# A change to a kernel

A Trainium2 kernel in raw Bass. Each change is traced through the code before it is run; then its result is given, and at the end why.

## The kernel

This version passes the check below. Parts that the changes do not touch are left out, as marked.

~~~python
import concourse.bass as bass
from concourse import mybir
from contextlib import ExitStack
BATCH, FEATURES, D = 2048, 27, 128
SMALL_VOCAB = 1000
ONEHOT_TABLES = 9
HALF, TILE = 256, 128
HALVES = BATCH // HALF
FIRST, LAST = 0, HALVES - 1
PAD = 32
GROUP = 4
J = HALF // GROUP
PG = FEATURES - 1
PAIRS = FEATURES * PG // 2
CHUNK_AT = (0, 120, 231, 351)
CHUNKS = tuple(b - a for a, b in zip(CHUNK_AT, CHUNK_AT[1:]))
CHUNK = max(CHUNKS)
H1, H2 = 512, 256
HIGH, LOW = 0, 1
def is_half(i, h):
    return isinstance(i, int) and i == h
def slots(vocabs):
    onehot = [f for f in range(FEATURES) if vocabs[f] == SMALL_VOCAB][:ONEHOT_TABLES]
    gathered = [f for f in range(FEATURES) if f not in onehot]
    return gathered, onehot
def pair_rows(order):
    rows = []
    for f in range(1, FEATURES):
        for g in range(f):
            a, b = max(order[f], order[g]), min(order[f], order[g])
            rows.append(D + a * (a - 1) // 2 + b)
    return rows
def pair_reads():
    reads = []
    for n in range(PG):
        at = n * (n + 1) // 2
        c = [at < edge for edge in CHUNK_AT[1:]].index(True)
        cuts = (0, 16, n + 1) if n + 1 in (17, 19, 23) else (0, n + 1)
        for a, b in zip(cuts, cuts[1:]):
            reads.append((n, c, at - CHUNK_AT[c] + a, a, b))
    return reads
def dlrm_tower(nc, bottom, ids, ids_onehot, tables, w_bottom_a, w_pairs, w_bottom_b, b1, w2, b2, w3, scratch, out):
    fp32, fp32r, i32 = mybir.dt.float32, mybir.dt.float32r, mybir.dt.int32
    ALU = mybir.AluOpType
    ACT = mybir.ActivationFunctionType
    gathered, onehot = slots([t.shape[0] for t in tables])
    NG, NO = len(gathered), len(onehot)
    VB = 8
    VP = SMALL_VOCAB // VB
    VP_A = VP // 16 * 16
    FQ = 4
    TQ = (NG + FQ - 1) // FQ
    RAWS = 5
    units = [tuple(range(q, min(q + 2, NO))) for q in range(0, NO, 2)]
    parts = [(n, q, v0) for n, unit in enumerate(units) for q in range(len(unit)) for v0 in range(2)]
    ID_SLOTS = 3
    HOT_SLOTS = 6
    assert len(units) == 5 and len(parts) % HOT_SLOTS == 0 and TQ == 5 and VP <= 128
    plan = ([("hot", 0), ("hot", 1), ("tile", 0, 0), ("hot", 2), ("tile", 0, 1), ("hot", 3), ("tile", 0, 2), ("hot", 4),
             ("tile", 0, 3), ("tile", 0, 4)] + [("tile", 1, u) for u in range(TQ)])
    BUILDS = len(plan)
    BUILD_BANKS, GRAM_BANKS = 2, 4
    banks = [use[1] % BUILD_BANKS if use[0] == "hot" else
             BUILD_BANKS + use[2] % GRAM_BANKS if use[1] == 0 else (use[2] + len(units)) % BUILD_BANKS for use in plan]
    def bank_slots(u):
        return range(u * FQ, min((u + 1) * FQ, NG))
    def nth(*use):
        return plan.index(use)
    HOTS = len(parts)
    HOTS_INSIDE = HOTS - len(units)
    def parts_of(n):
        return [a for a in range(HOTS) if parts[a][0] == n]
    def ends_unit(a):
        return a == parts_of(parts[a][0])[-1]
    def inside_before(a):
        return len([b for b in range(a) if not ends_unit(b)])
    GB = 8
    GU = TILE // GROUP // GB
    GRAMS = 2 * GU
    GC = GROUP * PG
    GR = (GROUP - 1) * PAD + PG
    RB = 4
    RG = (PG + RB - 1) // RB
    M1, M2 = H1 // 128, H2 // 128
    reads = pair_reads()
    CHUNK_READS = [len([r for r in reads if r[1] == c]) for c in range(3)]
    DENSE = M1 + M2 + 1
    TAIL = RG + 3
    def use_1(i, m):
        return (TAIL if is_half(i, LAST) else 0) + m
    def use_2(i, m):
        return use_1(i, M1 + m)
    def use_y(i):
        return use_1(i, M1 + M2)
    ctx = ExitStack()
    with ctx:
        def sb(name, shape, dt):
            return ctx.enter_context(nc.sbuf_tensor(name, shape, dt))
        def sem(name):
            return ctx.enter_context(nc.semaphore(name))
        KIB = 1024
# ... lines 102 to 104 left out
        weight_arena = sb("weight_arena", [128, 14 * KIB // 4], fp32)
        def in_arena(name, shape, dt, at):
            return nc.alloc_sbuf_tensor_at(name, shape, dt, offset=arena_at + at)
        def in_weight_arena(name, shape, dt, at):
            return nc.alloc_sbuf_tensor_at(name, shape, dt, offset=weight_arena_at + at)
        raw = in_arena("raw", [128, RAWS, VB * D], fp32, 0)
        gram = in_arena("gram", [GR, PG, J], fp32, 0)
        pairX = in_arena("pairX", [CHUNK, 3, HALF], fp32, 13 * KIB // 2)
        packed = in_arena("packed", [J, GROUP, PAIRS], fp32, 19 * KIB // 2)
        h2 = in_arena("h2", [128, M2, HALF], fp32, 15 * KIB)
        y = in_arena("y", [1, HALF], fp32, 17 * KIB)
        w1p_raw = in_weight_arena("w1p_raw", [CHUNK, 3, H1], fp32, 0)
        w1b_raw = in_weight_arena("w1b_raw", [128, H1], fp32, 6 * KIB)
        w2_raw = in_weight_arena("w2_raw", [128, M1, H2], fp32, 8 * KIB)
        w1b_more = in_weight_arena("w1b_more", [128, H1], fp32, 12 * KIB)
        pairT = in_weight_arena("pairT", [CHUNK, 2, 3, HALF], fp32r, 0)
        h1 = in_weight_arena("h1", [128, 2, M1, HALF], fp32r, 6 * KIB)
        embT = sb("embT", [128, HALF, PAD], fp32)
        rows = sb("rows", [128, 2, NG * D], fp32)
        idx = sb("idx", [128, BATCH // TILE, FEATURES], i32)
        table = sb("table", [128, NO, 2, VB * D], fp32r)
        id_raw = sb("id_raw", [128, ID_SLOTS, 2, HALF], i32)
        hot = sb("hot", [128, HOT_SLOTS, VB // 2, HALF], fp32r)
        vocab_i = sb("vocab_i", [128, VB], i32)
        vocab = sb("vocab", [128, VB], fp32)
# ... lines 130 to 138 left out
        ps_build = [ctx.enter_context(nc.psum_tensor(f"ps_build{i}", [128, 512], fp32)) for i in range(BUILD_BANKS)]
        ps_gram = [ctx.enter_context(nc.psum_tensor(f"ps_gram{i}", [128, 1024], fp32)) for i in range(2)]
        ps_dense = [ctx.enter_context(nc.psum_tensor(f"ps_dense{i}", [128, 512], fp32)) for i in range(2)]
# ... lines 142 to 148 left out
        gram_out = sem("gram_out")
        pairs_in = [sem(f"pairs_in{c}") for c in range(3)]
        pad_set = sem("pad_set")
# ... lines 152 to 161 left out
        emb_done = sem("emb_done")
        grammed = sem("grammed")
        gram_dve = sem("gram_dve")
        gram_act = sem("gram_act")
# ... lines 166 to 173 left out
        dense_act = sem("dense_act")
        pack_dve = sem("pack_dve")
        pack_act = sem("pack_act")
        dve_step = sem("dve_step")
        out_done = sem("out_done")
        WEIGHT_LOADS = 7
        LAYER1_STEPS = [(0, (0,)), (1, (1, 2)), (2, (3, 4)), (3, ())]
        def gram_pieces(t, u, k):
            rows_k = slice(PAD * k, min(PAD * (k + 1), GR))
            src = ps_gram[u % 2][rows_k, :].rearrange("p (h c) -> p h c", h=2)
            src = src[:, :, 0:GB // 2 * GC].rearrange("p h (g c) -> p c h g", g=GB // 2)[:, k * PG:(k + 1) * PG]
            j = (t * GU + u) * GB
            dst = gram[rows_k, :, j:j + GB].rearrange("p f (h g) -> p f h g", h=2)
            return dst, src
        gram_banks = [b[:, h * 512:(h + 1) * 512] for b in ps_gram for h in (0, 1)]
        all_banks = ps_dense + gram_banks + ps_build
        def build_at(s):
            return (ps_build + gram_banks)[banks[s]]
        def dense_at(i, w):
            ring = all_banks if is_half(i, LAST) else ps_dense
            return ring[w % len(ring)]
        def pack_pieces(u):
            for n in range(u * RB, min((u + 1) * RB, PG)):
                f = n + 1
                at = f * (f - 1) // 2
                src = dense_at(LAST, u)[0:J, (n % RB) * 128:(n % RB + 1) * 128]
                yield packed[0:J, :, at:at + f], src.rearrange("p (k g) -> p k g", k=GROUP)[:, :, 0:f]
        block = ctx.enter_context(nc.Block())
        @block.sync
        def _(sp):
            def load_idx(s, t0, t1):
                src = ids.rearrange("(t p) f -> p t f", p=TILE)
                sp.dma_start(idx[:, t0:t1, :], src[:, t0:t1, :]).then_inc(idx_in[s], 16)
            def load_ids(at, n):
                unit = units[n]
                src = ids_onehot[unit[0]:unit[-1] + 1, bass.ds(at, HALF)]
                s = n % ID_SLOTS
                sp.dma_start(id_raw[:, s, 0:len(unit), :],
                             src.unsqueeze(0).broadcast_to([128, len(unit), HALF])).then_inc(id_in[s], 16)
            def load_bottom(at):
                sp.dma_start(bot[:, :], bottom[:, bass.ds(at, HALF)]).then_inc(bot_in, 16)
            def load_table(q):
                src = tables[onehot[q]].rearrange("(p v) d -> p (v d)", v=VB)
                sp.dma_start(raw[0:VP_A, q % RAWS, :], src[0:VP_A, :]).then_inc(raw_in[q % RAWS], 16)
                sp.dma_start(raw[VP_A:VP, q % RAWS, :], src[VP_A:VP, :]).then_inc(raw_in[q % RAWS], 16)
            def store(i, at):
                sp.wait_ge(dense_act, (M2 + 1) * (i + 1))
                sp.sem_inc(loads_begun, 1)
                sp.dma_start(out[bass.ds(at, HALF), :].rearrange("b o -> o b"), y[:, :]).then_inc(out_done, 16)
            def next_ids(i, m, at, n):
                sp.wait_ge(hot_made, HOTS * i + parts_of(m)[-1] + 1)
                sp.sem_inc(loads_begun, 1)
                load_ids(at, n)
            def next_bottom(i, at):
                sp.wait_ge(bot_low, i)
                sp.sem_inc(loads_begun, 1)
                load_bottom(at)
            def write_gram(i):
                sp.wait_ge(gram_dve, GRAMS * (i + 1))
                sp.wait_ge(gram_act, GRAMS * (i + 1))
                sp.sem_inc(loads_begun, 1)
                for a, b in ((0, 96), (96, GR)):
                    sp.dma_start(scratch[a:b, :], gram[a:b, :, :].rearrange("p n j -> p (n j)")).then_inc(gram_out, 16)
            def read_pairs(i, some):
                if 0 in some:
                    sp.wait_ge(gram_out, 32 * (i + 1))
                    sp.sem_inc(loads_begun, 1)
                src = scratch.rearrange("(k r) (n j) -> r k n j", k=GROUP, n=PG)
                for s in some:
                    n, c, p, a, b = reads[s]
                    sp.dma_start(pairX[p:p + b - a, c, :].rearrange("p (k j) -> p k j", k=GROUP),
                                 src[a:b, :, n, :]).then_inc(pairs_in[c], 16)
            def half(i, at, more=True):
                next_ids(i, 0, at, 3)
                write_gram(i - 1)
                next_ids(i, 1, at, 4)
                read_pairs(i - 1, range(len(reads)))
                if more:
                    next_ids(i, 2, at + HALF, 2)
                next_bottom(i, at)
                if more:
                    next_ids(i, 3, at + HALF, 0)
                    next_ids(i, 4, at + HALF, 1)
                store(i - 1, at - HALF)
            load_idx(0, 0, 1)
            load_ids(0, 0)
            load_table(0)
            load_ids(0, 1)
            load_table(1)
            load_table(2)
# ... lines 264 to 267 left out
            for q in range(RAWS, NO):
                sp.wait_ge(table_low, q - RAWS + 1)
                sp.sem_inc(loads_begun, 1)
                load_table(q)
                if q == 6:
                    next_ids(0, 0, 0, 3)
            next_ids(0, 1, 0, 4)
            load_bottom(0)
            next_ids(0, 2, HALF, 2)
            next_ids(0, 3, HALF, 0)
            next_ids(0, 4, HALF, 1)
            half(1, HALF)
            with sp.Fori(2, LAST) as i:
                half(i, sp.snap(i * HALF))
            half(LAST, LAST * HALF, False)
            store(LAST, LAST * HALF)
            sp.wait_ge(out_done, 16 * HALVES)
        @block.gpsimd
        def _(pool):
# ... lines 287 to 291 left out
            def gather(i, t):
                for u in range(TQ):
                    if i > 0:
                        pool.wait_ge(built, BUILDS * (i - 1) + nth("tile", t, u) + 1)
                    pool.sem_inc(gathers_begun, 1)
                    for s in bank_slots(u):
                        f = gathered[s]
                        nc.gpsimd.indirect_dma_start(
                            rows[:, t, s * D:(s + 1) * D], None, tables[f],
                            bass.IndirectOffsetOnAxis(idx[:, 2 * i + t, f:f + 1], 0)).then_inc(rows_in[t][u], 16)
# ... lines 302 to 309 left out
        def _(dve):
            def low_part(dst, whole, high):
                return nc.vector.tensor_tensor(dst, whole, high.bitcast(fp32), ALU.subtract)
            def split_table(q):
                dve.wait_ge(table_high, q + 1)
                low_part(table[0:VP, q, LOW, :], raw[0:VP, q % RAWS, :], table[0:VP, q, HIGH, :]).then_inc(table_low, 1)
            def make_hot(i, a):
                n, q, v0 = parts[a]
                if q == v0 == 0:
                    s = n % ID_SLOTS
                    per_half = len(range(s, len(units), ID_SLOTS))
                    dve.wait_ge(id_in[s], 16 * (per_half * i + n // ID_SLOTS + 1))
                if a >= HOT_SLOTS or not is_half(i, FIRST):
                    h, used = (i, a - HOT_SLOTS) if a >= HOT_SLOTS else (i - 1, a - HOT_SLOTS + HOTS)
                    if ends_unit(used):
                        dve.wait_ge(built, BUILDS * h + nth("hot", parts[used][0]) + 1)
                    else:
                        dve.wait_ge(hot_used, HOTS_INSIDE * h + inside_before(used) + 1)
                for v in range(VB // 2):
                    row = v0 * VB // 2 + v
                    last = nc.vector.tensor_scalar(hot[0:VP, a % HOT_SLOTS, v, :], id_raw[0:VP, n % ID_SLOTS, q, :],
                                                   vocab[0:VP, row:row + 1], None, ALU.is_equal)
                last.then_inc(hot_made, 1)
            def empty_gram(i, t, u):
                if t == u == 0 and not is_half(i, FIRST):
                    dve.wait_ge(gram_out, 32 * i)
                dve.wait_ge(grammed, GRAMS * i + t * GU + u + 1)
                for k in (0, 1):
                    last = nc.vector.tensor_copy(*gram_pieces(t, u, k))
                last.then_inc(gram_dve, 1)
            def bottom_low(i):
                dve.wait_ge(bot_high, i + 1)
                low_part(botT[:, LOW, :], bot[:, :], botT[:, HIGH, :]).then_inc(bot_low, 1)
            def pairs_low(i, c):
                n = CHUNKS[c]
                dve.wait_ge(pair_high, 3 * i + c + 1)
                whole = dense_at(i, RG + c)[0:n, 0:HALF] if is_half(i, LAST) else pairX[0:n, c, :]
                low_part(pairT[0:n, LOW, c, :], whole, pairT[0:n, HIGH, c, :]).then_inc(pair_low, 1)
            def layer1_low(i, m):
                dve.wait_ge(h1_high, M1 * i + m + 1)
                low_part(h1[:, LOW, m, :], dense_at(i, use_1(i, m))[:, 0:HALF], h1[:, HIGH, m, :]).then_inc(dense_dve, 1)
            def add_w1b():
                dve.wait_ge(weights_in, 16 * WEIGHT_LOADS)
                nc.vector.tensor_tensor(w1b_raw[:, :], w1b_raw[:, :], w1b_more[:, :], ALU.add).then_inc(w1b_added, 1)
            def split_weights():
                dve.wait_ge(weights_high, 1)
                low_part(w1p[:, LOW, :, :], w1p_raw[:, :, :], w1p[:, HIGH, :, :]).then_inc(weights_low, 1)
                dve.wait_ge(weights_high, 2)
                low_part(w1b[:, LOW, :], w1b_raw[:, :], w1b[:, HIGH, :]).then_inc(weights_low, 1)
                dve.wait_ge(weights_high, 3)
                low_part(w2s[:, LOW, :, :], w2_raw[:, :, :], w2s[:, HIGH, :, :]).then_inc(weights_low, 1)
            def half(i, more=True):
                for a in range(HOT_SLOTS, HOTS):
                    make_hot(i, a)
                    if a == HOT_SLOTS + 1:
                        bottom_low(i - 1)
                    if is_half(i, FIRST + 1) and a == HOTS - 4:
                        add_w1b()
                if is_half(i, FIRST + 1):
                    split_weights()
                for u in range(GU):
                    empty_gram(i, 0, u)
                    if u < 3:
                        pairs_low(i - 1, u)
                for m in range(M1):
                    layer1_low(i - 1, m)
                    if more and m < 2:
                        make_hot(i + 1, m)
                for u in range(GU):
                    empty_gram(i, 1, u)
                    if more:
                        make_hot(i + 1, 2 + u)
            nc.vector.memset(embT[:, :, FEATURES:PAD], 0.0).then_inc(pad_set, 1)
            dve.wait_ge(consts_made, 1)
            nc.vector.tensor_copy(vocab[:, :], vocab_i[:, :]).then_inc(dve_step, 1)
            dve.wait_ge(dve_step, 1)
            for n, unit in enumerate(units):
                for a in parts_of(n):
                    make_hot(FIRST, a)
                for q in unit:
                    split_table(q)
            for n in range(GRAMS):
                empty_gram(FIRST, n // GU, n % GU)
                if n >= 2:
                    make_hot(1, n - 2)
            half(1)
            with dve.Fori(2, LAST) as i:
                half(i)
            half(LAST, False)
            bottom_low(LAST)
            for u in range(0, RG, 2):
                dve.wait_ge(densed, DENSE * LAST + u + 1)
                for dst, src in pack_pieces(u):
                    last = nc.vector.tensor_copy(dst, src)
                last.then_inc(pack_dve, 1)
            for c in range(3):
                pairs_low(LAST, c)
# ... lines 407 to 409 left out
        def _(act):
            def load_weights():
                for dst, src in ((w1b_raw[:, :], w_bottom_a), (w1b_more[:, :], w_bottom_b),
                                 (w1p_raw[:, :, :], w_pairs.rearrange("(c p) h -> p c h", c=3)),
                                 (w2_raw[:, :, :], w2.rearrange("(c p) h -> p c h", p=128)),
                                 (w3s[:, :], w3), (b1s[:, :], b1), (b2s[:, :], b2)):
                    act.dma_start(dst, src).then_inc(weights_in, 16)
            def split_table(q):
                act.wait_ge(raw_in[q % RAWS], 32 * (q // RAWS + 1))
                nc.scalar.copy(table[0:VP, q, HIGH, :], raw[0:VP, q % RAWS, :]).then_inc(table_high, 1)
            def split_weights(n):
                if n == 1:
                    act.wait_ge(weights_in, 16 * WEIGHT_LOADS)
                    nc.scalar.copy(w1p[:, HIGH, :, :], w1p_raw[:, :, :]).then_inc(weights_high, 1)
                if n == 3:
                    act.wait_ge(w1b_added, 1)
                    nc.scalar.copy(w1b[:, HIGH, :], w1b_raw[:, :]).then_inc(weights_high, 1)
                if n == 4:
                    nc.scalar.copy(w2s[:, HIGH, :, :], w2_raw[:, :, :]).then_inc(weights_high, 1)
                    act.wait_ge(weights_low, 3)
            def emb_hot(i, p):
                s = nth("hot", p)
                act.wait_ge(built, BUILDS * i + s + 1)
                n = len(units[p])
                src = build_at(s)[:, 0:n * HALF].rearrange("p (q b) -> p b q", q=n)
                f = NG + units[p][0]
                nc.scalar.copy(embT[:, :, f:f + n], src).then_inc(emb_done, 1)
            def emb_tile(i, t, u):
                s = nth("tile", t, u)
                n = len(bank_slots(u))
                act.wait_ge(built, BUILDS * i + s + 1)
                src = build_at(s)[:, 0:n * 128].rearrange("p (f b) -> p b f", f=n)
                nc.scalar.copy(embT[:, t * TILE:(t + 1) * TILE, u * FQ:u * FQ + n], src).then_inc(emb_done, 1)
            def empty_gram(i, t, u):
                if t == u == 0 and not is_half(i, FIRST):
                    act.wait_ge(gram_out, 32 * i)
                act.wait_ge(grammed, GRAMS * i + t * GU + u + 1)
                for k in (2, 3):
                    last = nc.scalar.copy(*gram_pieces(t, u, k))
                last.then_inc(gram_act, 1)
            def bottom_high(i):
                act.wait_ge(bot_in, 16 * (i + 1))
                nc.scalar.copy(botT[:, HIGH, :], bot[:, :]).then_inc(bot_high, 1)
            def pairs_high(i, c):
                n = CHUNKS[c]
                if is_half(i, LAST):
                    act.wait_ge(densed, DENSE * i + RG + c + 1)
                    whole = dense_at(i, RG + c)[0:n, 0:HALF]
                else:
                    act.wait_ge(pairs_in[c], 16 * CHUNK_READS[c] * (i + 1))
                    whole = pairX[0:n, c, :]
                nc.scalar.copy(pairT[0:n, HIGH, c, :], whole).then_inc(pair_high, 1)
            def layer1(i, m):
                w = use_1(i, m)
                act.wait_ge(densed, DENSE * i + w + 1)
                bank = dense_at(i, w)[:, 0:HALF]
                nc.scalar.activation(bank, bank, ACT.Relu, bias=b1s[:, m:m + 1]).then_inc(relu_done, 1)
                act.wait_ge(relu_done, M1 * i + m + 1)
                nc.scalar.copy(h1[:, HIGH, m, :], bank).then_inc(h1_high, 1)
            def layer2(i, m):
                w = use_2(i, m)
                act.wait_ge(densed, DENSE * i + w + 1)
                nc.scalar.activation(h2[:, m, :], dense_at(i, w)[:, 0:HALF], ACT.Relu,
                                     bias=b2s[:, m:m + 1]).then_inc(dense_act, 1)
            def layer3(i):
                w = use_y(i)
                act.wait_ge(densed, DENSE * i + w + 1)
                if not is_half(i, FIRST):
                    act.wait_ge(out_done, 16 * i)
                nc.scalar.copy(y[:, :].rearrange("p (j k) -> p k j", k=GROUP),
                               dense_at(i, w)[0:1, 0:HALF].rearrange("p (k j) -> p k j", k=GROUP)).then_inc(dense_act, 1)
            def features(i, dense=None):
                for use in plan[0:BUILDS - TQ]:
                    if use[0] == "hot":
                        emb_hot(i, use[1])
                        if is_half(i, FIRST + 1):
                            split_weights(use[1])
                    else:
                        emb_tile(i, use[1], use[2])
                    if use == ("hot", 0) and dense is not None:
                        bottom_high(dense)
            def first_tile(i, dense=None):
                for u in range(GU):
                    empty_gram(i, 0, u)
                    if dense is not None and u < 3:
                        pairs_high(dense, u)
            def second_rows(i, dense=None):
                for m, lookups in LAYER1_STEPS:
                    if dense is not None:
                        layer1(dense, m)
                    for u in lookups:
                        emb_tile(i, 1, u)
            def second_tile(i, dense=None):
                for u in range(GU):
                    empty_gram(i, 1, u)
                    if dense is not None and u < M2:
                        layer2(dense, u)
                    if dense is not None and u == M2:
                        layer3(dense)
            def half(i, dense):
                features(i, dense)
                first_tile(i, dense)
                second_rows(i, dense)
                second_tile(i, dense)
# ... lines 514 to 519 left out
            emb_tile(FIRST, 0, 0)
            split_table(6)
            split_table(7)
            emb_hot(FIRST, 2)
            emb_tile(FIRST, 0, 1)
            split_table(8)
            load_weights()
            emb_hot(FIRST, 3)
            emb_tile(FIRST, 0, 2)
            emb_hot(FIRST, 4)
            emb_tile(FIRST, 0, 3)
            emb_tile(FIRST, 0, 4)
            first_tile(FIRST)
# ... lines 533 to 539 left out
            for u in range(1, RG, 2):
                act.wait_ge(densed, DENSE * LAST + u + 1)
                for dst, src in pack_pieces(u):
                    last = nc.scalar.copy(dst, src)
                last.then_inc(pack_act, 1)
            for c in range(3):
                pairs_high(LAST, c)
# ... lines 547 to 552 left out
        def _(pe):
            def build_bank(i, s):
                same = [n for n in range(BUILDS) if banks[n] == banks[s]]
                if s > same[0]:
                    pe.wait_ge(emb_done, BUILDS * i + same[same.index(s) - 1] + 1)
                elif not is_half(i, FIRST):
                    pe.wait_ge(emb_done, BUILDS * (i - 1) + same[-1] + 1)
                    if banks[s] >= BUILD_BANKS:
                        pe.wait_ge(gram_dve, GRAMS * i)
                        pe.wait_ge(gram_act, GRAMS * i)
                return build_at(s)
            def dense_bank(i, w):
                if is_half(i, LAST):
                    freed = w - len(all_banks)
                    if w == 0:
                        pe.wait_ge(dense_act, (M2 + 1) * i)
                    if 0 <= freed < RG:
                        pe.wait_ge(pack_act if freed % 2 else pack_dve, freed // 2 + 1)
                    elif RG <= freed < TAIL:
                        pe.wait_ge(pair_low, 3 * i + freed - RG + 1)
                elif w < 2:
                    if not is_half(i, FIRST):
                        pe.wait_ge(dense_act, (M2 + 1) * i - w)
                elif w < 2 + M1:
                    pe.wait_ge(dense_dve, M1 * i + w - 1)
                else:
                    pe.wait_ge(dense_act, (M2 + 1) * i + 1)
                return dense_at(i, w)
            def onehot_unit(i, n):
                s = nth("hot", n)
                bank = build_bank(i, s)
                for a in parts_of(n):
# ... lines 585 to 588 left out
                    for v in range(VB // 2):
                        row = (v0 * VB // 2 + v) * D
                        for bits in (HIGH, LOW):
                            last = nc.tensor.matmul(bank[:, q * HALF:(q + 1) * HALF],
                                                    table[0:VP, units[n][q], bits, row:row + D],
                                                    hot[0:VP, a % HOT_SLOTS, v, :], start=(v0 == v == bits == 0),
                                                    stop=(v0 == 1 and v == VB // 2 - 1 and bits == LOW))
                    last.then_inc(built if ends_unit(a) else hot_used, 1)
            def transpose_tile(i, t, u):
                pe.wait_ge(rows_in[t][u], 16 * len(bank_slots(u)) * (i + 1))
                bank = build_bank(i, nth("tile", t, u))
                for f, s in enumerate(bank_slots(u)):
                    last = nc.tensor.transpose(bank[:, f * 128:(f + 1) * 128], rows[:, t, s * D:(s + 1) * D], ident[:, :])
                last.then_inc(built, 1)
            def pair_products(i, t, u, banks):
                v = t * GU + u
                if 0 in banks:
                    if u == 0:
                        pe.wait_ge(emb_done, BUILDS * i + nth("tile", t, TQ - 1) + 1)
                    if v >= 2:
                        pe.wait_ge(gram_dve, GRAMS * i + v - 1)
                        pe.wait_ge(gram_act, GRAMS * i + v - 1)
                for b in banks:
                    for g in range(GB // 2):
                        at = t * TILE + (u * GB + b * GB // 2 + g) * GROUP
                        c = b * 512 + g * GC
                        last = nc.tensor.matmul(ps_gram[u % 2][0:GR, c:c + GC],
                                                embT[:, at:at + GROUP, :].rearrange("p k g -> p (k g)")[:, 0:GR],
                                                embT[:, at:at + GROUP, 1:FEATURES], start=True, stop=True)
                if 1 in banks:
                    last.then_inc(grammed, 1)
            def split_product(bank, w, x, first=False, end=False):
                for m, (a, b) in enumerate(((HIGH, HIGH), (HIGH, LOW), (LOW, HIGH))):
                    last = nc.tensor.matmul(bank, w(a), x(b), start=(first and m == 0), stop=(end and m == 2))
                return last
            def layer1_bottom(i, m):
                if m == 0:
                    pe.wait_ge(bot_low, i + 1)
                if m == 0 and is_half(i, FIRST):
                    pe.wait_ge(weights_low, 3)
                split_product(dense_bank(i, use_1(i, m))[:, 0:HALF], lambda a: w1b[:, a, m * 128:(m + 1) * 128],
                              lambda b: botT[:, b, :], first=True)
            def layer1_pairs(i, m):
                for c in range(3):
                    n = CHUNKS[c]
                    if m == 0:
                        pe.wait_ge(pair_low, 3 * i + c + 1)
                    last = split_product(dense_at(i, use_1(i, m))[:, 0:HALF],
                                         lambda a: w1p[0:n, a, c, m * 128:(m + 1) * 128],
                                         lambda b: pairT[0:n, b, c, :], end=(c == 2))
                last.then_inc(densed, 1)
            def layer2(i, m, chunks=range(M1)):
                w = use_2(i, m)
                bank = dense_bank(i, w) if 0 in chunks else dense_at(i, w)
                cols = slice(m * 128, (m + 1) * 128)
                for c in chunks:
                    if m == 0:
                        pe.wait_ge(dense_dve, M1 * i + c + 1)
                    last = split_product(bank[:, 0:HALF], lambda a: w2s[:, a, c, cols], lambda b: h1[:, b, c, :],
                                         first=(c == 0), end=(c == M1 - 1))
                if M1 - 1 in chunks:
                    last.then_inc(densed, 1)
            def layer3(i):
                bank = dense_bank(i, use_y(i))
                for c in range(M2):
                    pe.wait_ge(dense_act, (M2 + 1) * i + c + 1)
                    last = nc.tensor.matmul(bank[0:1, 0:HALF], w3s[:, c:c + 1], h2[:, c, :],
                                            start=(c == 0), stop=(c == M2 - 1))
                last.then_inc(densed, 1)
            def relayout():
                pe.wait_ge(gram_dve, GRAMS * HALVES)
                pe.wait_ge(gram_act, GRAMS * HALVES)
                for u in range(RG):
                    bank = dense_bank(LAST, u)
                    for n in range(u * RB, min((u + 1) * RB, PG)):
                        last = nc.tensor.transpose(bank[0:J, (n % RB) * 128:(n % RB) * 128 + GR], gram[0:GR, n, :],
                                                   ident[0:GR, 0:GR])
                    last.then_inc(densed, 1)
            def pairs_back():
                pe.wait_ge(pack_dve, (RG + 1) // 2)
                pe.wait_ge(pack_act, RG // 2)
                for c in range(3):
                    bank = dense_bank(LAST, RG + c)
                    for k in range(GROUP):
                        last = nc.tensor.transpose(bank[0:CHUNKS[c], k * J:(k + 1) * J],
                                                   packed[0:J, k, CHUNK_AT[c]:CHUNK_AT[c + 1]], ident[0:J, 0:J])
                    last.then_inc(densed, 1)
            def features(i):
                for use in plan[0:BUILDS - TQ]:
                    if use[0] == "hot":
                        onehot_unit(i, use[1])
                    else:
                        transpose_tile(i, use[1], use[2])
            def first_tile(i):
                for u in range(GU):
                    pair_products(i, 0, u, (0, 1))
            def second_rows(i, dense=None):
                for m, lookups in LAYER1_STEPS:
                    if dense is not None:
                        layer1_bottom(dense, m)
                        layer1_pairs(dense, m)
                    for u in lookups:
                        transpose_tile(i, 1, u)
            def second_tile(i, dense=None):
                for u in range(GU):
                    pair_products(i, 1, u, (0, 1))
                    if dense is not None and u < M2:
                        layer2(dense, u)
                    if dense is not None and u == M2:
                        layer3(dense)
            def half(i, dense):
                features(i)
                first_tile(i)
                second_rows(i, dense)
                second_tile(i, dense)
            pe.wait_ge(consts_made, 3)
            features(FIRST)
            pe.wait_ge(pad_set, 1)
            first_tile(FIRST)
            second_rows(FIRST)
# ... lines 709 to 722 left out
            layer3(LAST)
def kernel(**inputs):
    import numpy as _np
    import concourse.bacc as _bacc
    from concourse import mybir as _mybir
    from concourse.bass_utils import run_bass_kernel_spmd as _run
    nc = _bacc.Bacc("TRN2", target_bir_lowering=False, num_devices=1, dynamic_dma_scratch_size=8192)
    tables = [_np.asarray(inputs[f"tbl_{f}"]) for f in range(FEATURES)]
    ids = _np.asarray(inputs["ids"])
    w1 = _np.asarray(inputs["W_top1"])
    gathered, onehot = slots([t.shape[0] for t in tables])
    bottom = _np.asarray(inputs["r_bottom_mlp_out"]).reshape(HALVES, J, GROUP, D)
    w_pairs = _np.zeros((3, CHUNK, H1), w1.dtype)
    for c in range(3):
        w_pairs[c, 0:CHUNKS[c]] = w1[pair_rows(gathered + onehot)[CHUNK_AT[c]:CHUNK_AT[c + 1]]]
    layouts = {
        "bottom": bottom.transpose(3, 0, 2, 1).reshape(D, BATCH),
        "ids": ids,
        "ids_onehot": ids[:, onehot].T,
        "w_bottom_a": w1[0:D],
        "w_pairs": w_pairs.reshape(3 * CHUNK, H1),
        "w_bottom_b": w1[D + PAIRS:],
        "b1": _np.asarray(inputs["b_top1"]).reshape(H1 // 128, 128).T,
# ... lines 746 to 749 left out
    arrays, args = {}, {}
    def operand(name, a):
        a = _np.ascontiguousarray(a)
        arrays[name + "_dram"] = a
        return nc.dram_tensor(name + "_dram", a.shape, _mybir.dt.from_np(a.dtype), kind="ExternalInput").ap()
    for name, a in layouts.items():
        args[name] = operand(name, a)
    args["tables"] = [operand(f"tbl_{f}", t) for f, t in enumerate(tables)]
    args["scratch"] = nc.dram_tensor("gram_dram", (128, PG * J), _mybir.dt.float32, kind="Internal").ap()
    args["out"] = nc.dram_tensor("y_dram", (BATCH, 1), _mybir.dt.float32, kind="ExternalOutput").ap()
    dlrm_tower(nc, **args)
    r = _run(nc, [arrays], core_ids=[0])
    return r.results[0]["y_dram"]
~~~

## The check

Each version is built for the chip and then run in the instruction-level simulator with its race detector on. The run must end, and the outputs must be finite and agree with the reference within bounds. A version can fail by a data race, a semaphore race, a deadlock, NaN or inf, wrong values, a read of memory that it has not written, or a refusal by the build. The simulator fills memory that was never written with NaN and refuses most reads of bytes that still belong to an earlier tile.

## Change 1, to the kernel above

~~~diff
--- before.py
+++ after.py
@@ -3,7 +3,7 @@
 from contextlib import ExitStack
 BATCH, FEATURES, D = 2048, 27, 128
 SMALL_VOCAB = 1000
-ONEHOT_TABLES = 9
+ONEHOT_TABLES = 10
 HALF, TILE = 256, 128
 HALVES = BATCH // HALF
 FIRST, LAST = 0, HALVES - 1
@@ -54,7 +54,7 @@
     units = [tuple(range(q, min(q + 2, NO))) for q in range(0, NO, 2)]
     parts = [(n, q, v0) for n, unit in enumerate(units) for q in range(len(unit)) for v0 in range(2)]
     ID_SLOTS = 3
-    HOT_SLOTS = 6
+    HOT_SLOTS = 5
     assert len(units) == 5 and len(parts) % HOT_SLOTS == 0 and TQ == 5 and VP <= 128
     plan = ([("hot", 0), ("hot", 1), ("tile", 0, 0), ("hot", 2), ("tile", 0, 1), ("hot", 3), ("tile", 0, 2), ("hot", 4),
              ("tile", 0, 3), ("tile", 0, 4)] + [("tile", 1, u) for u in range(TQ)])
@@ -78,6 +78,8 @@
     GU = TILE // GROUP // GB
     GRAMS = 2 * GU
     GC = GROUP * PG
+    JT = TILE // GROUP
+    GM = GROUP * FEATURES - 1
     GR = (GROUP - 1) * PAD + PG
     RB = 4
     RG = (PG + RB - 1) // RB
@@ -108,18 +110,23 @@
         def in_weight_arena(name, shape, dt, at):
             return nc.alloc_sbuf_tensor_at(name, shape, dt, offset=weight_arena_at + at)
         raw = in_arena("raw", [128, RAWS, VB * D], fp32, 0)
-        gram = in_arena("gram", [GR, PG, J], fp32, 0)
-        pairX = in_arena("pairX", [CHUNK, 3, HALF], fp32, 13 * KIB // 2)
-        packed = in_arena("packed", [J, GROUP, PAIRS], fp32, 19 * KIB // 2)
-        h2 = in_arena("h2", [128, M2, HALF], fp32, 15 * KIB)
-        y = in_arena("y", [1, HALF], fp32, 17 * KIB)
+        gram = in_arena("gram", [GM, GROUP, PG, JT], fp32, 0)
+        gram_end = in_arena("gram_end", [GR, PG, J], fp32, 0)
+        packed = in_arena("packed", [J, GROUP, PAIRS], fp32, 13 * KIB // 2)
+        pairX = in_arena("pairX", [CHUNK, 3, HALF], fp32, 13 * KIB)
+        h2 = in_arena("h2", [128, M2, HALF], fp32, 16 * KIB)
+        y = in_arena("y", [1, HALF], fp32, 18 * KIB)
         w1p_raw = in_weight_arena("w1p_raw", [CHUNK, 3, H1], fp32, 0)
         w1b_raw = in_weight_arena("w1b_raw", [128, H1], fp32, 6 * KIB)
         w2_raw = in_weight_arena("w2_raw", [128, M1, H2], fp32, 8 * KIB)
         w1b_more = in_weight_arena("w1b_more", [128, H1], fp32, 12 * KIB)
         pairT = in_weight_arena("pairT", [CHUNK, 2, 3, HALF], fp32r, 0)
         h1 = in_weight_arena("h1", [128, 2, M1, HALF], fp32r, 6 * KIB)
-        embT = sb("embT", [128, HALF, PAD], fp32)
+        emb_at = (nc.sbuf_base + 31) // 32 * 32
+        embT_end = sb("embT_end", [128, HALF, PAD], fp32)
+        embT = nc.alloc_sbuf_tensor_at("embT", [128, HALF, FEATURES], fp32, offset=emb_at)
+        def emb(i):
+            return embT_end if is_half(i, LAST) else embT
         rows = sb("rows", [128, 2, NG * D], fp32)
         idx = sb("idx", [128, BATCH // TILE, FEATURES], i32)
         table = sb("table", [128, NO, 2, VB * D], fp32r)
@@ -177,13 +184,18 @@
         dve_step = sem("dve_step")
         out_done = sem("out_done")
         WEIGHT_LOADS = 7
+        TILE_OUT = 16 * GROUP
         LAYER1_STEPS = [(0, (0,)), (1, (1, 2)), (2, (3, 4)), (3, ())]
+        def gram_bank(u, h):
+            src = ps_gram[u % 2][0:GM, h * 512:h * 512 + GB // 2 * GC].rearrange("p (g c) -> p c g", c=GC)
+            j = u * GB + h * GB // 2
+            return gram.rearrange("p k n j -> p (k n) j")[:, :, j:j + GB // 2], src
         def gram_pieces(t, u, k):
             rows_k = slice(PAD * k, min(PAD * (k + 1), GR))
             src = ps_gram[u % 2][rows_k, :].rearrange("p (h c) -> p h c", h=2)
             src = src[:, :, 0:GB // 2 * GC].rearrange("p h (g c) -> p c h g", g=GB // 2)[:, k * PG:(k + 1) * PG]
             j = (t * GU + u) * GB
-            dst = gram[rows_k, :, j:j + GB].rearrange("p f (h g) -> p f h g", h=2)
+            dst = gram_end[rows_k, :, j:j + GB].rearrange("p f (h g) -> p f h g", h=2)
             return dst, src
         gram_banks = [b[:, h * 512:(h + 1) * 512] for b in ps_gram for h in (0, 1)]
         all_banks = ps_dense + gram_banks + ps_build
@@ -228,24 +240,25 @@
                 sp.wait_ge(bot_low, i)
                 sp.sem_inc(loads_begun, 1)
                 load_bottom(at)
-            def write_gram(i):
-                sp.wait_ge(gram_dve, GRAMS * (i + 1))
-                sp.wait_ge(gram_act, GRAMS * (i + 1))
+            def write_gram(i, t):
+                sp.wait_ge(gram_dve, GRAMS * i + GU * (t + 1))
+                sp.wait_ge(gram_act, GRAMS * i + GU * (t + 1))
                 sp.sem_inc(loads_begun, 1)
-                for a, b in ((0, 96), (96, GR)):
-                    sp.dma_start(scratch[a:b, :], gram[a:b, :, :].rearrange("p n j -> p (n j)")).then_inc(gram_out, 16)
+                for k in range(GROUP):
+                    src = gram[k * FEATURES:k * FEATURES + PG, k, :, :].rearrange("p n j -> p (n j)")
+                    sp.dma_start(scratch[t * GROUP + k, :, :, :].rearrange("r n j -> r (n j)"), src).then_inc(gram_out, 16)
             def read_pairs(i, some):
                 if 0 in some:
-                    sp.wait_ge(gram_out, 32 * (i + 1))
+                    sp.wait_ge(gram_out, TILE_OUT * 2 * (i + 1))
                     sp.sem_inc(loads_begun, 1)
-                src = scratch.rearrange("(k r) (n j) -> r k n j", k=GROUP, n=PG)
+                src = scratch.rearrange("g r n j -> r g n j")
                 for s in some:
                     n, c, p, a, b = reads[s]
-                    sp.dma_start(pairX[p:p + b - a, c, :].rearrange("p (k j) -> p k j", k=GROUP),
+                    sp.dma_start(pairX[p:p + b - a, c, :].rearrange("p (g j) -> p g j", j=JT),
                                  src[a:b, :, n, :]).then_inc(pairs_in[c], 16)
             def half(i, at, more=True):
                 next_ids(i, 0, at, 3)
-                write_gram(i - 1)
+                write_gram(i - 1, 1)
                 next_ids(i, 1, at, 4)
                 read_pairs(i - 1, range(len(reads)))
                 if more:
@@ -254,6 +267,7 @@
                 if more:
                     next_ids(i, 3, at + HALF, 0)
                     next_ids(i, 4, at + HALF, 1)
+                    write_gram(i, 0)
                 store(i - 1, at - HALF)
             load_idx(0, 0, 1)
             load_ids(0, 0)
@@ -271,11 +285,13 @@
                 load_table(q)
                 if q == 6:
                     next_ids(0, 0, 0, 3)
-            next_ids(0, 1, 0, 4)
+                if q == 8:
+                    next_ids(0, 1, 0, 4)
             load_bottom(0)
             next_ids(0, 2, HALF, 2)
             next_ids(0, 3, HALF, 0)
             next_ids(0, 4, HALF, 1)
+            write_gram(0, 0)
             half(1, HALF)
             with sp.Fori(2, LAST) as i:
                 half(i, sp.snap(i * HALF))
@@ -331,12 +347,16 @@
                                                    vocab[0:VP, row:row + 1], None, ALU.is_equal)
                 last.then_inc(hot_made, 1)
             def empty_gram(i, t, u):
-                if t == u == 0 and not is_half(i, FIRST):
-                    dve.wait_ge(gram_out, 32 * i)
+                if u == 0 and t == 0 and not is_half(i, FIRST):
+                    dve.wait_ge(gram_out, TILE_OUT * 2 * i)
+                if u == 0 and t == 1 and not is_half(i, LAST):
+                    dve.wait_ge(gram_out, TILE_OUT * (2 * i + 1))
                 dve.wait_ge(grammed, GRAMS * i + t * GU + u + 1)
-                for k in (0, 1):
-                    last = nc.vector.tensor_copy(*gram_pieces(t, u, k))
-                last.then_inc(gram_dve, 1)
+                if is_half(i, LAST):
+                    nc.vector.tensor_copy(*gram_pieces(t, u, 0))
+                    nc.vector.tensor_copy(*gram_pieces(t, u, 1)).then_inc(gram_dve, 1)
+                else:
+                    nc.vector.tensor_copy(*gram_bank(u, 0)).then_inc(gram_dve, 1)
             def bottom_low(i):
                 dve.wait_ge(bot_high, i + 1)
                 low_part(botT[:, LOW, :], bot[:, :], botT[:, HIGH, :]).then_inc(bot_low, 1)
@@ -373,13 +393,14 @@
                         pairs_low(i - 1, u)
                 for m in range(M1):
                     layer1_low(i - 1, m)
-                    if more and m < 2:
-                        make_hot(i + 1, m)
+                    if more and m == 0:
+                        make_hot(i + 1, 0)
                 for u in range(GU):
                     empty_gram(i, 1, u)
                     if more:
-                        make_hot(i + 1, 2 + u)
-            nc.vector.memset(embT[:, :, FEATURES:PAD], 0.0).then_inc(pad_set, 1)
+                        make_hot(i + 1, 1 + u)
+            emb_more = embT_end.rearrange("p b g -> p (b g)")[:, HALF * FEATURES:HALF * PAD]
+            nc.vector.memset(emb_more, 0.0).then_inc(pad_set, 1)
             dve.wait_ge(consts_made, 1)
             nc.vector.tensor_copy(vocab[:, :], vocab_i[:, :]).then_inc(dve_step, 1)
             dve.wait_ge(dve_step, 1)
@@ -390,8 +411,8 @@
                     split_table(q)
             for n in range(GRAMS):
                 empty_gram(FIRST, n // GU, n % GU)
-                if n >= 2:
-                    make_hot(1, n - 2)
+                if n >= GRAMS - HOT_SLOTS:
+                    make_hot(1, n - GRAMS + HOT_SLOTS)
             half(1)
             with dve.Fori(2, LAST) as i:
                 half(i)
@@ -433,20 +454,24 @@
                 n = len(units[p])
                 src = build_at(s)[:, 0:n * HALF].rearrange("p (q b) -> p b q", q=n)
                 f = NG + units[p][0]
-                nc.scalar.copy(embT[:, :, f:f + n], src).then_inc(emb_done, 1)
+                nc.scalar.copy(emb(i)[:, :, f:f + n], src).then_inc(emb_done, 1)
             def emb_tile(i, t, u):
                 s = nth("tile", t, u)
                 n = len(bank_slots(u))
                 act.wait_ge(built, BUILDS * i + s + 1)
                 src = build_at(s)[:, 0:n * 128].rearrange("p (f b) -> p b f", f=n)
-                nc.scalar.copy(embT[:, t * TILE:(t + 1) * TILE, u * FQ:u * FQ + n], src).then_inc(emb_done, 1)
+                nc.scalar.copy(emb(i)[:, t * TILE:(t + 1) * TILE, u * FQ:u * FQ + n], src).then_inc(emb_done, 1)
             def empty_gram(i, t, u):
-                if t == u == 0 and not is_half(i, FIRST):
-                    act.wait_ge(gram_out, 32 * i)
+                if u == 0 and t == 0 and not is_half(i, FIRST):
+                    act.wait_ge(gram_out, TILE_OUT * 2 * i)
+                if u == 0 and t == 1 and not is_half(i, LAST):
+                    act.wait_ge(gram_out, TILE_OUT * (2 * i + 1))
                 act.wait_ge(grammed, GRAMS * i + t * GU + u + 1)
-                for k in (2, 3):
-                    last = nc.scalar.copy(*gram_pieces(t, u, k))
-                last.then_inc(gram_act, 1)
+                if is_half(i, LAST):
+                    nc.scalar.copy(*gram_pieces(t, u, 2))
+                    nc.scalar.copy(*gram_pieces(t, u, 3)).then_inc(gram_act, 1)
+                else:
+                    nc.scalar.copy(*gram_bank(u, 1)).then_inc(gram_act, 1)
             def bottom_high(i):
                 act.wait_ge(bot_in, 16 * (i + 1))
                 nc.scalar.copy(botT[:, HIGH, :], bot[:, :]).then_inc(bot_high, 1)
@@ -476,8 +501,13 @@
                 act.wait_ge(densed, DENSE * i + w + 1)
                 if not is_half(i, FIRST):
                     act.wait_ge(out_done, 16 * i)
-                nc.scalar.copy(y[:, :].rearrange("p (j k) -> p k j", k=GROUP),
-                               dense_at(i, w)[0:1, 0:HALF].rearrange("p (k j) -> p k j", k=GROUP)).then_inc(dense_act, 1)
+                bank = dense_at(i, w)[0:1, 0:HALF]
+                if is_half(i, LAST):
+                    nc.scalar.copy(y[:, :].rearrange("p (j k) -> p k j", k=GROUP),
+                                   bank.rearrange("p (k j) -> p k j", k=GROUP)).then_inc(dense_act, 1)
+                else:
+                    nc.scalar.copy(y[:, :].rearrange("p (t j k) -> p t k j", t=2, k=GROUP),
+                                   bank.rearrange("p (t k j) -> p t k j", t=2, k=GROUP)).then_inc(dense_act, 1)
             def features(i, dense=None):
                 for use in plan[0:BUILDS - TQ]:
                     if use[0] == "hot":
@@ -523,6 +553,7 @@
             emb_hot(FIRST, 2)
             emb_tile(FIRST, 0, 1)
             split_table(8)
+            split_table(9)
             load_weights()
             emb_hot(FIRST, 3)
             emb_tile(FIRST, 0, 2)
@@ -612,9 +643,14 @@
                     for g in range(GB // 2):
                         at = t * TILE + (u * GB + b * GB // 2 + g) * GROUP
                         c = b * 512 + g * GC
-                        last = nc.tensor.matmul(ps_gram[u % 2][0:GR, c:c + GC],
-                                                embT[:, at:at + GROUP, :].rearrange("p k g -> p (k g)")[:, 0:GR],
-                                                embT[:, at:at + GROUP, 1:FEATURES], start=True, stop=True)
+                        if is_half(i, LAST):
+                            last = nc.tensor.matmul(ps_gram[u % 2][0:GR, c:c + GC],
+                                                    embT_end[:, at:at + GROUP, :].rearrange("p k g -> p (k g)")[:, 0:GR],
+                                                    embT_end[:, at:at + GROUP, 1:FEATURES], start=True, stop=True)
+                        else:
+                            last = nc.tensor.matmul(ps_gram[u % 2][0:GM, c:c + GC],
+                                                    embT[:, at:at + GROUP, :].rearrange("p k g -> p (k g)")[:, 0:GM],
+                                                    embT[:, at:at + GROUP, 1:FEATURES], start=True, stop=True)
                 if 1 in banks:
                     last.then_inc(grammed, 1)
             def split_product(bank, w, x, first=False, end=False):
@@ -661,7 +697,7 @@
                 for u in range(RG):
                     bank = dense_bank(LAST, u)
                     for n in range(u * RB, min((u + 1) * RB, PG)):
-                        last = nc.tensor.transpose(bank[0:J, (n % RB) * 128:(n % RB) * 128 + GR], gram[0:GR, n, :],
+                        last = nc.tensor.transpose(bank[0:J, (n % RB) * 128:(n % RB) * 128 + GR], gram_end[0:GR, n, :],
                                                    ident[0:GR, 0:GR])
                     last.then_inc(densed, 1)
             def pairs_back():
@@ -726,17 +762,19 @@
     import concourse.bacc as _bacc
     from concourse import mybir as _mybir
     from concourse.bass_utils import run_bass_kernel_spmd as _run
-    nc = _bacc.Bacc("TRN2", target_bir_lowering=False, num_devices=1, dynamic_dma_scratch_size=8192)
+    nc = _bacc.Bacc("TRN2", target_bir_lowering=False, num_devices=1, dynamic_dma_scratch_size=4096)
     tables = [_np.asarray(inputs[f"tbl_{f}"]) for f in range(FEATURES)]
     ids = _np.asarray(inputs["ids"])
     w1 = _np.asarray(inputs["W_top1"])
     gathered, onehot = slots([t.shape[0] for t in tables])
-    bottom = _np.asarray(inputs["r_bottom_mlp_out"]).reshape(HALVES, J, GROUP, D)
+    bottom = _np.asarray(inputs["r_bottom_mlp_out"])
+    by_tile = bottom.reshape(2 * HALVES, TILE // GROUP, GROUP, D).transpose(3, 0, 2, 1).reshape(D, BATCH)
+    by_half = bottom.reshape(HALVES, J, GROUP, D).transpose(3, 0, 2, 1).reshape(D, BATCH)
     w_pairs = _np.zeros((3, CHUNK, H1), w1.dtype)
     for c in range(3):
         w_pairs[c, 0:CHUNKS[c]] = w1[pair_rows(gathered + onehot)[CHUNK_AT[c]:CHUNK_AT[c + 1]]]
     layouts = {
-        "bottom": bottom.transpose(3, 0, 2, 1).reshape(D, BATCH),
+        "bottom": _np.concatenate([by_tile[:, 0:LAST * HALF], by_half[:, LAST * HALF:]], axis=1),
         "ids": ids,
         "ids_onehot": ids[:, onehot].T,
         "w_bottom_a": w1[0:D],
@@ -755,7 +793,7 @@
     for name, a in layouts.items():
         args[name] = operand(name, a)
     args["tables"] = [operand(f"tbl_{f}", t) for f, t in enumerate(tables)]
-    args["scratch"] = nc.dram_tensor("gram_dram", (128, PG * J), _mybir.dt.float32, kind="Internal").ap()
+    args["scratch"] = nc.dram_tensor("gram_dram", (2 * GROUP, PG, PG, TILE // GROUP), _mybir.dt.float32, kind="Internal").ap()
     args["out"] = nc.dram_tensor("y_dram", (BATCH, 1), _mybir.dt.float32, kind="ExternalOutput").ap()
     dlrm_tower(nc, **args)
     r = _run(nc, [arrays], core_ids=[0])
~~~

### Trace

1. The hunks in order.
- Constants: `ONEHOT_TABLES` 9 to 10, `HOT_SLOTS` 6 to 5; new `JT`=32, `GM`=107.
- Arena: `gram` becomes [107,4,26,32]; `gram_end` is added; `packed`, `pairX`, `h2`, `y` move.
- `embT_end` (pitch 32) and `embT` (pitch 27) share bytes; `emb(i)` selects one.
- `gram_bank` is added, with one PSUM bank per engine outside LAST; `gram_pieces` now writes `gram_end`.
- SP: `write_gram(i, t)` issues four DMAs per tile; `read_pairs`, the id load at q==8 and the `write_gram` placements change.
- DVE and ACT: `empty_gram` waits, `make_hot` placement, the memset region, the `y` layout and `split_table(9)`.
- PE: Gram matmuls have two forms; `relayout` reads `gram_end`.
- Host: DMA scratch 4096, `bottom` order, `scratch` shape.

2. Shapes. NO=10 gives NG=17, TQ=(17+3)//4=5, five units of two and 20 parts; 20%5=0, so the assert holds if ten tables have 1000 rows (inputs not shown). HOTS=20, HOTS_INSIDE=15. Unit n owns parts 4n to 4n+3. `embT` slots 0..16 come from gathers and 17..26 from units, so all 27 are written.

3. Space. `table` +8192 B, `rows` -1024, `hot` -4096, DMA scratch -4096: net -1024 B. `embT_end` keeps the old 32 KiB. Arena: `gram` is 4*26*32*4=13312 B, ending at 13 KiB; `pairX` 13 to 16, `h2` 16 to 18, `y` 18 to 19, inside the 20 KiB that `raw` needs. `gram_end` ends at 6.5 KiB, and `packed` (5616 B) runs from there to below 12 KiB. No growth. Whether a 4096-byte scratch suits the builder cannot be read here; each gather moves only 128 rows.

4. Do five hot slots deadlock start-up? DVE makes 0..3 and splits tables 0,1. `make_hot(0,5)` waits `hot_used>=1` (part 0, table 0 split); 6 and 7 free parts 1 and 2, tables 0,1. Parts 8..11 free 3..6, needing tables up to 3, split after unit 1. Parts 12..15 free 7..10 (tables 4,5); 16..19 free 11..14 (tables 6,7). Each needed split precedes on DVE. SP loads q=9 after `table_low>=5`, and `next_ids(0,1,0,4)` at q==8 waits `hot_made>=8`, which needs only table 1. Unit 4's ids are thus issued before q=9's wait. ACT's `split_table(9)` waits `raw_in[4]>=64`; that load needs DVE's split of table 4, reached without `emb_hot(3)`. PE's waits inside `onehot_unit` are partly left out. The printed chain has no cycle.

5. Premade parts. In FIRST, n=3..7 make parts 0..4 of half 1. Part 0 has used=15, which ends unit 3, so it waits on `built`; part 1 has used=16 and waits `hot_used>=13`, as `inside_before(16)`=12. In a middle half, part 0 follows m==0 and 1..4 follow u=0..3; the next half starts at 5. Part 4 needs unit 1's ids, issued by `next_ids(i,4,at+HALF,1)` before `write_gram(i,0)`. Half 1's `w1b_added` comes after a=16, whose wait is for unit 2. It closes.

6. Gram data. The stationary operand is embT flat 0:107, so row k*27+g, g<26, is all written. The moving operand gives column k*26+n. Four products of 104 columns fill 416 of a bank's 512. `gram_bank` copies [107,104,4] to [107,104,4]; DVE takes h=0 and ACT h=1, different banks, and j=u*8+h*4+g. In SBUF their columns are disjoint. PE reuses a pair only after `gram_dve` and `gram_act` reach 8i+v-1. DMA reads diagonal blocks `gram[k*27:k*27+26, k]`.

7. Does refilling `gram` race with DMA? Per half `gram_out` gains 64+64. `empty_gram(i,1,0)` waits 64*(2i+1); `empty_gram(i,0,0)` waits 128i. For i=0: 64 before tile 1; half 1 waits 128, then 192; half 7 waits 896 = 7*128 and has no second wait because tile 1 goes to `gram_end` columns 32..63, which nobody drains. Can a later write meet the 64*(2i+1) wait? `write_gram(i,1)` waits for both engines' 8i+8, so it is behind that wait. No semaphore race.

8. Is this wait circular? SP reaches `write_gram(i,0)` after `next_ids(i,4)` (`hot_made>=20i+20`) and `bot_low>=i`, both produced before DVE's tile 0 empties. It then needs 8i+4, before tile 1 on both engines. `store(i-1)` follows it, not precedes it, so layer 3 in the second tile is not demanded early. FIRST has `write_gram(0,0)` after its id loads. No cycle.

9. DRAM reuse: can `write_gram(i,0)` overwrite scratch[0:4] while `read_pairs(i-1)` still reads it? Both issue from SP, and the Trainium skill's DMA page gives no order between two such DMAs, only the full completion count. ACT's `first_tile` runs `empty_gram(i,0,u)` then `pairs_high(i-1,u)` for u=0,1,2, each waiting the full `pairs_in[c]`; only after these does u=3 raise `gram_act` to 8i+4. `sp.wait_ge(gram_act, GRAMS * i + GU * (t + 1))` with t=0 waits for exactly that. Ordered.

10. `embT` against `embT_end`. LAST's ACT writes wait for LAST's `built`; matmuls complete in program order, so all LAST-1 Gram reads are done. Within LAST, tile 1 writes samples 128..255 and PE's tile 0 products read 0..127, at one pitch. Who writes the pads LAST reads? Flat 0..6911 were fully written as `embT`; 6912..8191 were set by the `emb_more` memset, ordered by `pad_set`. Pads below 6912 hold stale but finite values. They reach only rows 27..31 of each block, and column 26 and up are dropped by `[:, :, 0:f]`, f<=26. No NaN and no effect. `emb_at` rounds the base before `embT_end` is placed; the preceding arena's placement lines are partly left out, but any matching 32-byte start works.

11. LAST's `gram_end` covers bytes the other engine wrote in LAST-1; the chain engine, `gram_act`/`gram_dve`, SP, DMA, `gram_out`>=896 orders them. `packed` comes later still. FIRST's `gram` over `raw`: DVE has finished its splits, and ACT starts after `grammed`, behind the one-hot products of table 9.

12. Order of samples. Scratch reads give columns (t,k,j); `by_tile` gives tile, k, j; `y` is undone by `"p (t j k) -> p t k j"`. LAST keeps (k, j over 64) in `gram_end`, `by_half` and its own `y` branch. Dense work for half 6 inside half 7 receives i=6, so it takes the tile form. Consistent. `loads_begun` gains one increment per half; any waiter is in lines left out.

13. No fault follows from the printed lines. The riskiest new access is `write_gram(i,0)` over scratch still being read, closed by the `gram_act` wait of step 9. Residual doubt lies in the smaller DMA scratch and the hidden lines. The forecast is a pass.

Verdict before the run: it passes the check (chance of passing: 84 in 100).

### Result

The version read memory that it had not written, or went out of bounds.

~~~text
RuntimeError: Attempt to read data for sbuf tensor embT_end (id: 21) accessed memory that's potentially conflicting with
  - embT_62 (line 127, 
~~~

## Trying a fix

The message, cut after "line 127,", refuses a read through `embT_end` of bytes still belonging to `embT`, which line 127 of the changed file allocates over it. In LAST the stationary operand is `embT_end`, flat 0:122 of four samples, including columns 27..31 of the first three. LAST's copies write only columns 0..26. Halves 0 to 6 wrote flat 0..6911 through `embT`, so the pads of samples 0..215 remain `embT`'s; `emb_more` writes only 6912..8191. The change's pitch-27 alias sets this off. Step 10 saw the stale pads and accepted them. A repair must write all pads through `embT_end` after half 6's Gram reads and before LAST's, if the two stay separately allocated and LAST's reads stay as they are. DVE can do it before `half(LAST, False)`, having waited for `grammed` 56. `gram_end` and `packed` are fully rewritten before being read.

~~~diff
--- before.py
+++ after.py
@@ -417,4 +417,5 @@
             with dve.Fori(2, LAST) as i:
                 half(i)
+            nc.vector.memset(embT_end[:, :, FEATURES:PAD], 0.0).then_inc(pad_set, 1)
             half(LAST, False)
             bottom_low(LAST)
@@ -637,4 +638,6 @@
                     if u == 0:
                         pe.wait_ge(emb_done, BUILDS * i + nth("tile", t, TQ - 1) + 1)
+                        if is_half(i, LAST):
+                            pe.wait_ge(pad_set, 2)
                     if v >= 2:
                         pe.wait_ge(gram_dve, GRAMS * i + v - 1)
~~~

Every pad now belongs to `embT_end`, and PE waits for `pad_set` 2 before LAST's products. The memset follows `grammed` 56, hence every old read and PE's wait for 1, so the second increment is safe. ACT may write columns 0..26 meanwhile, on disjoint bytes. DVE needs nothing further from PE before the memset, so no cycle appears, and no space is added. The main risk is a fault that the early stop hid, in LAST's tail or the race report. Chance of passing: 83 in 100.

The patched version passed the check.

The run confirms that no refused read is left and that the second memset and wait bring no race or deadlock; it was not run on a chip. PE's calls for the last half are among the lines left out, so that the patch makes no cycle there rests on the run and not on the printed code. By the code the patch changes no output: writing the pads afresh under the name `embT_end` only quiets the check. It costs a second memset and two more waits. `emb_more` now looks redundant, though this is untested. "A repair must write all pads" is too strong: samples 216..255 had theirs, and each group's fourth is unread.

## Why change 1 failed

The check decides this by ownership: most reads of bytes that belong to another tensor are refused, this one among them, whatever finite value they hold. Before the change a single `embT` had all its pads zeroed under its own name. By the code, a chip would not be harmed (not run): the pads feed only output rows 27 to 31 of a block, and `[:, :, 0:f]` with f at most 26 drops those rows.

The trace in hindsight. Step 10 went wrong at its close, "No NaN and no effect". That settles the values but not the ownership. It assumed that a write made through `embT` counts for a read through `embT_end`. Listing the last writer, by name, of sample 0's slots 27 to 31 would have given `embT`. Step 13 then ranked the scratch reuse as the riskiest access and never returned to this one.

Step 4 also has small slips. Parts 12 to 15 free parts 7 to 10, which use tables 3 to 5, not only 4 and 5. Parts 16 to 19 free parts 11 to 14, which use tables 5 to 7, not only 6 and 7. Those splits also come earlier on DVE, so that conclusion is unchanged. Step 12 miscounts `loads_begun`: the first half gains two increments (the load of q=9 and `write_gram(0, 0)`), each middle half gains one, and the last half gains none.

The patched version has the listing come out right: the last writer of every pad that the last half reads is a memset through `embT_end`, ordered by `pad_set` 2.

To carry over. When a change lays two separately allocated tensors over the same bytes, list every element that each read covers, padding included, and check that its last write was made under the name being read. Showing that the stale value is finite and later discarded does not satisfy this check.
